# A change to a kernel

A Trainium2 kernel in raw Bass. Each change is traced through the code before it is run; then its result is given, and at the end why.

## The inputs

The reference program's inputs, by name, type and shape:

~~~text
L0_attn_x: float32 [2, 2048, 128]
L0_attn_time_decay: float32 [128]
L0_attn_time_first: float32 [128]
L0_attn_time_shift: float32 [1, 1, 128]
L0_attn_Wk: float32 [128, 128]
L0_attn_Wv: float32 [128, 128]
L0_attn_Wr: float32 [128, 128]
L0_attn_Wck: float32 [512, 128]
L0_attn_Wcv: float32 [128, 512]
L0_attn_Wcr: float32 [128, 128]
L0_attn_ln1_w: float32 [128]
L0_attn_ln1_b: float32 [128]
L0_attn_ln2_w: float32 [128]
L0_attn_ln2_b: float32 [128]
L0_ffn_w1_w: float32 [512, 128]
L0_ffn_w1_s: float32 [512]
L0_ffn_w2_w: float32 [512, 128]
L0_ffn_w2_s: float32 [512]
L0_ffn_h1_w: float32 [512, 512]
L0_ffn_h1_s: float32 [512]
L0_ffn_h2_w: float32 [512, 512]
L0_ffn_h2_s: float32 [512]
L0_ffn_w3_w: float32 [128, 512]
L0_ffn_w3_s: float32 [128]
L1_attn_W_in: float32 [128, 512]
L1_attn_conv_w: float32 [4, 1, 256]
L1_attn_conv_b: float32 [256]
L1_attn_W_x: float32 [256, 96]
L1_attn_W_dt: float32 [64, 256]
L1_attn_b_dt: float32 [256]
L1_attn_A_log: float32 [256, 16]
L1_attn_D: float32 [256]
L1_attn_W_out: float32 [256, 128]
L1_ffn_gate_w: float32 [128, 8]
L1_ffn_gate_b: float32 [8]
L1_ffn_w1: float32 [8, 128, 512]
L1_ffn_w3: float32 [8, 128, 512]
L1_ffn_w2: float32 [8, 512, 128]
~~~

## The kernel

This version passes the check below. Parts that the changes do not touch are left out, as marked.

~~~python
from contextlib import ExitStack, contextmanager
import concourse.bass as bass
from concourse import mybir
F32 = mybir.dt.float32
BF16 = mybir.dt.bfloat16
F16 = mybir.dt.float16
ALU = mybir.AluOpType
ACT = mybir.ActivationFunctionType
AX = mybir.AxisListType
P = 128
B = 2
T = 2048
N = 512
NT = T // N
FFN = 512
FC = FFN // P
INTER = 256
CB = INTER // P
DST = 16
DTR = 64
TAPS = 4
E = 8
# ... lines 23 to 28 stand in the diff
    ("time_first", 1), ("time_shift", 1), ("ln1_w", 1), ("ln1_b", 1), ("ln2_w", 1), ("ln2_b", 1),
    ("w1_s", FC), ("w2_s", FC), ("h1_s", FC), ("h2_s", FC), ("w3_s", 1),
    ("conv_w", TAPS * CB), ("conv_b", CB), ("b_dt", CB), ("D", CB), ("A_log", CB * DST), ("gate_b", E),
):
    VECS[_name] = NV
    NV += _count
# ... lines 35 to 41 stand in the diff
    with ctx:
        def sb(name, shape, dt=F32, scope=ctx):
            return scope.enter_context(nc.sbuf_tensor(name, shape, dt))
        def sem(name):
            return ctx.enter_context(nc.semaphore(name))
        X = sb("X", [P, B, T])
        vec = sb("vec", [P, NV])
        const = sb("const", [P, 3, P])
        ident, centre, ones = const[:, 0, :], const[:, 1, :], const[:, 2, :]
# ... lines 51 to 56 left out
        gatew = sb("gatew", [P, E])
        small = sb("small", [P, 8])
        eps_c, eps2_c, one_p_ts, one_m_ts, ts_m_b, zero_c = (small[:, i:i + 1] for i in range(6))
# ... lines 60 to 68 left out
        convw = sb("convw", [P, CB, TAPS, P])
        xn3 = sb("xn3", [P, N + TAPS - 1])
        h3 = sb("h3", [P, CB, N])
        sgate3 = sb("sgate3", [P, CB, N])
        with ExitStack() as mem12:
            XA = sb("XA", [P, B, T], scope=mem12)
# ... lines 75 to 81 left out
            G.X, G.XA, G.G2, G.vec, G.const, G.ident, G.centre = (
                X, XA, G2, vec, const, ident, centre)
            G.ones, G.sel, G.attw, G.cvw, G.ternw, G.hidw, G.w3w = (
                ones, sel, attw, cvw, ternw, hidw, w3w)
            G.ssmw, G.win, G.wx, G.wout, G.dtw, G.gatew, G.eps_c = (
                ssmw, win, wx, wout, dtw, gatew, eps_c)
# ... lines 88 to 93 left out
            G.dt_w, G.moe_w13, G.moe_w2, G.gate_w, G.consts, G.selectors, G.iota_c = (
                dt_w, moe_w13, moe_w2, gate_w, consts, selectors, iota_c)
# ... lines 96 to 101 stand in the diff
                return finish(nc, ctx, XA, outT)
            phase_ffn(nc, G)
        G.moe_hi = sb("moe_hi", [P, PIECES, 2 * FFN], F16)
        G.moe_lo = sb("moe_lo", [P, PIECES, 2 * FFN], F16)
# ... lines 106 to 110 left out
        else:
            finish(nc, ctx, X, outT)
def finish(nc, ctx, src, outT):
    done = ctx.enter_context(nc.semaphore("out_done"))
# ... lines 115 to 127 left out
def phase_time_mix(nc, G):
    vec, X, XA, G2, col, ds = G.vec, G.X, G.XA, G.G2, G.col, G.ds
    mem = ExitStack()
    with mem:
        def sb(name, shape, dt=F32):
            return mem.enter_context(nc.sbuf_tensor(name, shape, dt))
        sq = sb("sq1", [P, B, N])
        lnv = sb("lnv1", [P, B, 2 * N])
        rstd = sb("rstd1", [P, B, 2 * N])
        xn = sb("xn1", [P, 2, B, N])
# ... lines 138 to 157 left out
        S = mem.enter_context(semaphores_of_phase(nc, "tm_", names))
# ... lines 159 to 178 left out
        def _(pe):
# ... lines 180 to 182 left out
            def centre(t):
                if t >= 1:
                    pe.wait_ge(G.x_loaded, t * 16)
                for b in range(B):
                    if t == 0:
                        pe.wait_ge(S[f"x_row{b}"], 16)
                    if t >= 1:
                        pe.wait_ge(S["ln1"], at(t - 1, b))
                    if t >= 3:
                        pe.wait_ge(S["scaled2"], at(t - 3, b))
                    nc.tensor.matmul(C[b][:], G.centre, X[:, b, ds(t)], start=True, stop=True).then_inc(S["centred"], 1)
            def variance(t):
                for b in range(B):
                    pe.wait_ge(S["squared"], at(t, b))
                    if t >= 2:
                        pe.wait_ge(S["gate"], at(t - 1, b))
                    nc.tensor.matmul(variance_bank(t, b)[:], G.ones, sq[:, b, :], start=True, stop=True)\
                      .then_inc(S["variance"], 1)
# ... lines 201 to 270 left out
        def _(act):
# ... lines 272 to 276 left out
            def square(t):
                for b in range(B):
                    act.wait_ge(S["centred"], at(t, b))
                    if t >= 3:
                        act.wait_ge(S["variance2"], at(t - 3, b))
                    nc.scalar.activation(sq[:, b, :], C[b][:], ACT.Square).then_inc(S["squared"], 1)
            def inverse_roots(t):
                for b in range(B):
# ... lines 285 to 287 left out
                    nc.scalar.activation(lnv[:, b, N:2 * N], bank[:], ACT.Ln, bias=G.eps2_c,
                                         scale=1.0 + EPS).then_inc(S["logs"], 1)
# ... lines 290 to 316 left out
            def value_weights(t):
                for b in range(B):
# ... lines 319 to 321 left out
                    nc.scalar.activation(wv[:, b, :], dd[:, b, :], ACT.Sigmoid, scale=-1.0,
                                         bias=col("time_first")).then_inc(S["vweight"], 1)
# ... lines 324 to 363 left out
        def _(dve):
# ... lines 365 to 382 left out
            def normalise(t):
                for b in range(B):
                    dve.wait_ge(S["rstd"], at(t, b))
                    if t >= 2:
                        dve.wait_ge(S["added"], at(t - 2, b))
                    nc.vector.tensor_tensor(xn[:, t % 2, b, :], C[b][:], rstd[:, b, 0:N], ALU.mult).then_inc(S["xn"], 1)
                    if t >= 1:
                        dve.wait_ge(S["carried"], t)
                    nc.vector.scalar_tensor_tensor(out=run[:, b, 0, 1:N + 1], in0=C[b][:], scalar=col("ln1_w"),
                                                   in1=rstd[:, b, N:2 * N], op0=ALU.mult,
                                                   op1=ALU.mult).then_inc(S["ln1"], 1)
# ... lines 394 to 500 left out
def phase_ffn(nc, G):
    vec, X, XA, G2, col, ds = G.vec, G.X, G.XA, G.G2, G.col, G.ds
# ... lines 503 to 505 left out
    with mem:
        def sb(name, shape, dt=F32):
            return mem.enter_context(nc.sbuf_tensor(name, shape, dt))
# ... lines 509 to 511 left out
        relu = sb("relu2", [P, 2, N])
# ... lines 513 to 515 left out
        sq = sb("sq2", [P, B, N])
        lnv = rstd = sq
# ... lines 518 to 539 left out
        Y = [mem.enter_context(nc.psum_tensor(f"pY2_{b}", [P, N], F32)) for b in range(B)]
# ... lines 541 to 552 left out
        S = mem.enter_context(semaphores_of_phase(nc, "ffn_", names))
# ... lines 554 to 558 left out
        GROUPS = 2 * B * FC
# ... lines 560 to 610 left out
                nc.tensor.matmul(Y[b][:], G.ones, sq[:, b, :], start=True, stop=True).then_inc(S["varianceC"], 1)
# ... lines 612 to 718 left out
            nc.tensor.matmul(R[0][:], G.centre, X[:, 0, 0:N], start=True, stop=True).then_inc(G.ssm["centred"], 1)
# ... lines 720 to 723 left out
            nc.tensor.matmul(R[3][:], G.ones, z[:, 0, :], start=True, stop=True).then_inc(G.ssm["variance"], 1)
# ... lines 725 to 738 left out
        def _(act):
            def square(b, src, done, ready, count, scale=1.0):
                act.wait_ge(ready, count)
                nc.scalar.activation(sq[:, b, :], src[:], ACT.Square, scale=scale).then_inc(done, 1)
            def inverse_root(b, src, variance, log, done, count):
                act.wait_ge(variance, count)
                nc.scalar.activation(lnv[:, b, :], src[:], ACT.Ln, bias=G.eps_c).then_inc(log, 1)
                act.wait_ge(log, count)
                nc.scalar.activation(rstd[:, b, :], lnv[:, b, :], ACT.Exp, scale=-0.5).then_inc(done, 1)
# ... lines 748 to 821 left out
            def body(t, first, last_):
# ... lines 823 to 825 left out
                for b in range(B):
                    for f in range(FC):
# ... lines 828 to 831 left out
                        nc.scalar.activation(silu[:, i % 2, :], R[2 * (i % 2)][:], ACT.Silu,
                                             scale=col("w1_s", f)).then_inc(S["silus"], 1)
# ... lines 834 to 906 left out
        def _(dve):
# ... lines 908 to 912 left out
            def scale(b, src, ready, done, count, dst, factor=1.0):
# ... lines 914 to 1025 left out
            def body(t, first, last_):
# ... lines 1027 to 1049 left out
                for g in range(GROUPS):
                    layer, b, o = group(g)
                    staged, high, low, hi, lo, factor = ((S["gelu1"], S["gelu1_high"], S["gelu1_low"], B_hi, B_lo, G1S),
# ... lines 1053 to 1086 left out
            nc.vector.tensor_tensor(G.xn3[:, TAPS - 1:], R[0][:], mix[:, 0, :], ALU.mult).then_inc(G.ssm["normed"], 1)
# ... lines 1088 to 1103 left out
def is_last(t, b):
    return isinstance(t, int) and t == NT - 1 and b == B - 1
# ... lines 1106 to 1112 left out
def phase_ssm(nc, G):
    vec, X, col, ds = G.vec, G.X, G.col, G.ds
    mem = ExitStack()
    BC = 2 * DST
    LAG = 3
    RING = 4
    with mem:
        def sb(name, shape, dt=F32):
            return mem.enter_context(nc.sbuf_tensor(name, shape, dt))
        negA = sb("negA3", [P, CB, DST])
        wsum = sb("wsum3", [P, CB])
        sq = sb("sq3", [P, B, N])
        lnv = rstd = sq
        convw = G.convw
        xn = [G.xn3, sb("xn3_1", [P, N + TAPS - 1])]
# ... lines 1128 to 1132 left out
        split = sb("split3", [3 * BC, B, N], BF16)
# ... lines 1134 to 1145 left out
        Q = [mem.enter_context(nc.psum_tensor(f"pQ3_{i}", [P, N], F32)) for i in range(2)]
        S = G.ssm
# ... lines 1148 to 1161 left out
            return bcastB(n) if c else DD[:, 0, :]
        def piece(t, b, k):
# ... lines 1164 to 1169 stand in the diff
        def _(sp):
            sp.dma_start(G.gatew[:, :], G.gate_w).then_inc(G.gate_loaded, 16)
            w2 = G.moe_w2.rearrange("p (e u) m -> p e (u m)", e=E // 2)
            for i in range(PIECES):
                if i >= 2:
                    sp.wait_ge(S["w_low"], i - 1)
# ... lines 1176 to 1178 left out
        def _(pe):
            def prep(t, b, step):
                if step == 0:
                    wait_past(pe, S["relu"], chunk(t, b, 0) - 1)
                    wait_past(pe, S["scaledC"], at(t, b) - 3)
                    nc.tensor.matmul(Q[0][:], G.centre, X[:, b, ds(t)], start=True, stop=True)\
                      .then_inc(S["centred"], 1)
                elif step == 1:
                    pe.wait_ge(S["squared"], at(t, b))
                    wait_past(pe, S["logC"], at(t, b) - 3)
                    nc.tensor.matmul(Q[1][:], G.ones, sq[:, b, :], start=True, stop=True).then_inc(S["variance"], 1)
                elif step in (2, 3, 4, 5):
                    c, half_ = divmod(step - 2, 2)
                    if step == 2:
                        pe.wait_ge(S["normed"], at(t, b))
# ... lines 1194 to 1196 left out
                    if half_:
                        last.then_inc(S["conv"], 1)
                elif step == 6:
                    for c in range(CB):
                        pe.wait_ge(S["parked"], chunk(t, b, c))
                        nc.tensor.matmul(Q[c][:], G.win[:, (CB + c) * P:(CB + c + 1) * P], xn[b][:, TAPS - 1:],
                                         start=True, stop=True).then_inc(S["projected"], 1)
                elif step in (7, 8):
# ... lines 1205 to 1207 left out
                    for c in range(CB):
                        last = nc.tensor.matmul(Q[q][0:hi - lo, :], G.wx[:, c, lo:hi], h[b][:, c, :],
                                                start=c == 0, stop=c == CB - 1)
                    last.then_inc(S["xproj"], 1)
                elif step == 9:
                    pe.wait_ge(S["ts_in"], at(t, b))
                    pe.wait_ge(S["whole"], at(t, b))
# ... lines 1215 to 1221 stand in the diff
                    for c in range(CB):
                        last = nc.tensor.matmul(Q[0][:], G.wout[:, c, :], ygate[:, c, :],
                                                start=c == 0, stop=c == CB - 1)
                    last.then_inc(S["down"], 1)
                elif step == 1:
                    pe.wait_ge(S["squaredC"], at(t, b))
                    nc.tensor.matmul(Q[1][:], G.ones, sq[:, b, :], start=True, stop=True)\
                      .then_inc(S["varianceC"], 1)
# ... lines 1230 to 1241 left out
            def body(t, b):
                for n in range(DST):
                    if n == 0:
                        pe.wait_ge(S["split3"], at(t, b))
                    wait_past(pe, S["scan"], state(t, b, n) - 2)
                    nc.tensor.matmul(bcastB(n), G.sel[:, n, :], split[:, b, :], start=True, stop=True)\
                      .then_inc(S["bcastB"], 1)
                    wait_past(pe, S["c_in"], state(t, b, n) - 1)
                    nc.tensor.matmul(CC[:], G.sel[:, DST + n, :], split[:, b, :],
                                     start=True, stop=True).then_inc(S["bcastC"], 1)
                    if n < LAG and not is_first(t, b):
# ... lines 1253 to 1258 stand in the diff
                        accumulate(t, b, n - LAG)
            PE_PREP, PE_TAIL = (0, 1, 2, 3, 4, 5, 6, 8, 9, 10), (12, 14)
# ... lines 1261 to 1277 left out
        def _(act):
            def inverse_root(variance, log, done, t, b):
                act.wait_ge(variance, at(t, b))
                nc.scalar.activation(lnv[:, b, :], Q[1][:], ACT.Ln, bias=G.eps_c).then_inc(log, 1)
                act.wait_ge(log, at(t, b))
                nc.scalar.activation(rstd[:, b, :], lnv[:, b, :], ACT.Exp, scale=-0.5).then_inc(done, 1)
            def prep(t, b, step):
                if step == 0:
                    act.wait_ge(S["centred"], at(t, b))
                    nc.scalar.activation(sq[:, b, :], Q[0][:], ACT.Square).then_inc(S["squared"], 1)
# ... lines 1288 to 1295 left out
                elif step == 4:
                    act.wait_ge(S["parked"], chunk(t, b, CB - 1))
                    nc.scalar.activation(h[b][:, :, :], h[b][:, :, :], ACT.Silu).then_inc(S["h"], 1)
                    for c in range(CB):
                        act.wait_ge(S["projected"], chunk(t, b, c))
                        nc.scalar.activation(sgate[b][:, c, :], Q[c][:], ACT.Silu).then_inc(S["gates"], 1)
                    act.preload_act_table_set("natural_log_exp_and_others")
                elif step == 5:
                    act.wait_ge(S["xproj"], chunk(t, b, 0))
                    wait_past(act, S["bcastC"], state(t, b, 0) - 1 - DST)
                    nc.scalar.activation(split[:, b, :], Q[1][0:3 * BC, :], ACT.Copy).then_inc(S["split1"], 1)
                    nc.scalar.activation(rest[:, b, :], Q[1][0:3 * BC, :], ACT.Copy).then_inc(S["whole"], 1)
                elif step == 6:
                    act.wait_ge(S["xproj"], chunk(t, b, 1))
                    nc.scalar.activation(tsb[:, b, :], Q[0][0:DTR, :], ACT.Copy).then_inc(S["ts_in"], 1)
                elif step == 7:
                    act.wait_ge(S["rest1"], at(t, b))
                    nc.scalar.activation(split[0:2 * BC, b, :], rest[0:2 * BC, b, :], ACT.Copy).then_inc(S["split2"], 1)
                    for c in range(CB):
                        act.wait_ge(S["dt_in"], chunk(t, b, c))
                        wait_past(act, S["dBu"], state(t, b, 0) - 1 - DST)
                        nc.scalar.activation(dtu[:, b, c, :], Q[c][:], ACT.Abs, bias=col("b_dt", c))\
                          .then_inc(S["magnitude"], 1)
                        nc.scalar.activation(dt[:, b, c, :], Q[c][:], ACT.Relu, bias=col("b_dt", c))\
                          .then_inc(S["relu"], 1)
                elif step == 8:
                    act.wait_ge(S["magnitude"], chunk(t, b, CB - 1))
                    nc.scalar.activation(dtu[:, b, :, :], dtu[:, b, :, :], ACT.Exp, scale=-1.0).then_inc(S["expm"], 1)
# ... lines 1324 to 1331 stand in the diff
                elif step == 1:
                    inverse_root(S["varianceC"], S["logC"], S["rstdC"], t, b)
            def decay(t, b, n):
                wait_past(act, S["scan"], slot_before(t, b, n))
                for c in range(CB):
                    last = nc.scalar.activation(dA[:, slot(b, n), c, :], dt[:, b, c, :], ACT.Exp,
                                                scale=negA[:, c, n:n + 1])
                last.then_inc(S["dA"], 1)
            def body(t, b):
                for n in range(DST):
# ... lines 1342 to 1346 left out
                    nc.scalar.activation(csb[:, slot(b, n), 0, :], CC[:], ACT.Copy).then_inc(S["c_in"], 1)
                    if n + 1 < DST:
# ... lines 1349 to 1354 stand in the diff
                        split_weights(t, b, (2, 7).index(n))
            def split_weights(t, b, k):
                act.wait_ge(S[f"w_in{k}"], at(t, b) * 16)
                nc.scalar.activation(G.moe_hi[:, piece(t, b, k), :].rearrange("p a m -> p (a m)"), raw[:, k, :], ACT.Copy,
                                     scale=WS).then_inc(S["w_high"], 1)
                nc.scalar.activation(raw[:, k, :], raw[:, k, :], ACT.Copy, scale=WS).then_inc(S["w_scaled"], 1)
            ACT_PREP, ACT_TAIL = (0, 1, 4, 5, 6, 8, 9, 10, 11, 12), (13, 14)
            act.preload_act_table_set("natural_log_exp_and_others")
            nc.scalar.activation(negA[:, :, :].rearrange("p c n -> p (c n)"),
                                 vec[:, VECS["A_log"]:VECS["A_log"] + CB * DST], ACT.Exp).then_inc(S["logA"], 1)
            act.wait_ge(S["xproj"], 1)
            nc.scalar.activation(tsb[:, 0, :], Q[0][0:DTR, :], ACT.Copy).then_inc(S["ts_in"], 1)
            act.wait_ge(S["xproj"], 2)
            nc.scalar.activation(split[:, 0, :], Q[1][0:3 * BC, :], ACT.Copy).then_inc(S["split1"], 1)
            nc.scalar.activation(rest[:, 0, :], Q[1][0:3 * BC, :], ACT.Copy).then_inc(S["whole"], 1)
            for c in range(CB):
                act.wait_ge(S["dt_in"], c + 1)
                nc.scalar.activation(dtu[:, 0, c, :], YB[c][:], ACT.Abs, bias=col("b_dt", c)).then_inc(S["magnitude"], 1)
# ... lines 1373 to 1379 left out
        def _(pool):
            def prep(t, b, step):
# ... lines 1382 to 1385 left out
                elif step == 1:
                    pool.wait_ge(S["split2"], at(t, b))
                    nc.gpsimd.tensor_tensor(split[0:BC, b, :], rest[0:BC, b, :], split[0:BC, b, :], ALU.subtract)\
                      .then_inc(S["split3"], 1)
# ... lines 1390 to 1397 left out
            def tail(t, b, step):
                if step == 0:
                    pool.wait_ge(S["y"], chunk(t, b, CB - 1))
                    wait_past(pool, S["down"], at(t, b) - 1)
                    nc.gpsimd.tensor_tensor(ygate[:, :, :], h[b][:, :, :], sgate[b][:, :, :], ALU.mult)\
                      .then_inc(S["ygated"], 1)
                elif step == 1:
# ... lines 1405 to 1410 stand in the diff
                for n in range(DST):
                    pool.wait_ge(S["scan"], state(t, b, n))
# ... lines 1413 to 1415 left out
                                            csb[:, slot(b, n), :, :].to_broadcast([P, CB, N]), ALU.mult)\
                      .then_inc(S["prod"], 1)
# ... lines 1418 to 1423 stand in the diff
                        split_weights(t, b, (4, 8).index(n))
            def split_weights(t, b, k):
                pool.wait_ge(S["w_scaled"], 2 * at(t, b) - 1 + k)
                nc.gpsimd.tensor_tensor(G.moe_lo[:, piece(t, b, k), :].rearrange("p a m -> p (a m)"), raw[:, k, :],
                                        G.moe_hi[:, piece(t, b, k), :].rearrange("p a m -> p (a m)"), ALU.subtract)\
                  .then_inc(S["w_low"], 1)
# ... lines 1430 to 1433 left out
        def _(dve):
            def prep(t, b):
                dve.wait_ge(S["rstd"], at(t, b))
                if not is_start(t):
                    nc.vector.tensor_copy(xn[b][:, 0:TAPS - 1], xn[b][:, N:N + TAPS - 1]).then_inc(S["halo"], 1)
                    dve.wait_ge(S["halo"], at(t, b) - B)
                nc.vector.tensor_tensor(xn[b][:, TAPS - 1:], Q[0][:], rstd[:, b, :], ALU.mult)\
                  .then_inc(S["normed"], 1)
            def tail(t, b, step):
# ... lines 1443 to 1447 left out
                elif step == 1:
                    dve.wait_ge(S["rstdC"], at(t, b))
                    wait_past(dve, S["addedC"], at(t, b) - B)
                    nc.vector.tensor_tensor(scaled[:, b, :], Q[0][:], rstd[:, b, :], ALU.mult)\
                      .then_inc(S["scaledC"], 1)
# ... lines 1453 to 1513 left out
def phase_moe(nc, G):
    vec, X, ds = G.vec, G.X, G.ds
    mem = ExitStack()
    TC = N // P
    GROUPS = NT * B
    CHUNKS = GROUPS * TC
# ... lines 1520 to 1533 left out
    with mem:
        def sb(name, shape, dt=F32):
            return mem.enter_context(nc.sbuf_tensor(name, shape, dt))
# ... lines 1537 to 1546 left out
        ones16 = sb("ones16_4", [P, P], F16)
        ident16 = sb("ident16_4", [P, P], F16)
        later = sb("later4", [P, P], F16)
# ... lines 1550 to 1556 stand in the diff
        logits = sb("logits4", [P, E, CHUNKS])
        best = sb("best4", [P, 2, CHUNKS])
# ... lines 1559 to 1604 left out
        scaled = sq
        total = hid[:, :, :].rearrange("p r (j d) -> p r j d", j=TC)
# ... lines 1607 to 1609 left out
        scale = sb("scale4", [P, CHUNKS])
        R1 = mem.enter_context(nc.psum_tensor("pR1_4", [P, 2, N], F32))
# ... lines 1612 to 1618 stand in the diff
        listed_soon, listed_late = Y[:, 0, 0:2 * SOON], Y[:, 1, 0:2 * LATE]
        names = ("lanes lanes_in consts "
                 "centred squared variance logs rstd normed xn_high xn_low scores turned rows_out rows_out2 rows_in0 rows_in1 "
# ... lines 1622 to 1624 left out
                 "gathered0 gathered1 gathered2 gathered3 gathered4 gathered5 gathered6 gathered7 scattered0 scattered1 scattered2 scattered3 x_turned x_in up silus hidden hid_high hid_low down y_out "
                 "back0 back1 back2 back3 back4 back5 back6 back7 summed minus squaredC weighted logC rstdC scale scaledC turnedC addedC stored").split()
        S = mem.enter_context(semaphores_of_phase(nc, "moe_", names))
        block = mem.enter_context(nc.Block())
        def tile_of(i):
# ... lines 1630 to 1635 stand in the diff
            for i in range(GROUPS):
                sp.wait_ge(S["rows_out"], i + 1)
                sp.wait_ge(S["rows_out2"], min(i + 1, GROUPS - 2))
                sp.dma_start(by_part[:, slab(i), :], xt[:, i % 2, :, :]).then_inc(S[f"rows_in{i % 2}"], 16)
# ... lines 1640 to 1642 left out
            for i in range(GROUPS):
                sp.dma_start(back[:, :, slab(i), :], by_pair[:, :, slab(i), :]).then_inc(S[f"back{i}"], 16)
            for i in range(GROUPS):
                b, t = tile_of(i)
                sp.wait_ge(S["addedC"], i + 1)
                sp.dma_start(G.outT[:, b, t], X[:, b, t]).then_inc(S["stored"], 16)
            sp.wait_ge(S["stored"], GROUPS * 16)
        @block.tensor
        def _(pe):
            def product(out, w_hi, w_lo, x_hi, x_lo, start, stop):
                nc.tensor.matmul(out, w_hi, x_hi, start=start, stop=False)
                nc.tensor.matmul(out, w_hi, x_lo, start=False, stop=False)
# ... lines 1655 to 1700 stand in the diff
            nc.tensor.matmul(XG[:, 1, 0:E * CHUNKS], later[:, :], flat, start=True, stop=False)
            pe.wait_ge(S["so_far"], 1)
            nc.tensor.matmul(counts, ones16[:, :], so_far[:, :, CHUNKS - 1], start=True, stop=True)\
              .then_inc(S["counted"], 1)
            nc.tensor.matmul(XG[:, 1, 0:E * CHUNKS], ones16[:, :], flat_so_far, start=False, stop=True)\
# ... lines 1706 to 1744 left out
            def down(n, e):
# ... lines 1746 to 1759 left out
                last.then_inc(S["down"], 1)
# ... lines 1761 to 1765 left out
            for n in range(UNITS):
                i, u = divmod(n, 2)
# ... lines 1768 to 1771 left out
                if n >= LAG:
                    down(n - LAG, es[(n - LAG) // 2])
            for n in range(UNITS - LAG, UNITS):
                down(n, es[n // 2])
            for i in range(GROUPS):
                pe.wait_ge(S["scaledC"], i + 1)
                if i >= 2:
                    pe.wait_ge(S["addedC"], i - 1)
                for j in range(TC):
                    last = nc.tensor.matmul(R1[:, i % 2, j * P:(j + 1) * P], scaled[:, i % 2, j * P:(j + 1) * P], G.ident,
                                            start=True, stop=True)
                last.then_inc(S["turnedC"], 1)
# ... lines 1784 to 1820 stand in the diff
            nc.scalar.activation(ratio[:, :], gap[:, :], ACT.Exp).then_inc(S["ratio"], 1)
            act.wait_ge(S["ratio"], 1)
            nc.scalar.activation(logs2[:, :], ratio[:, :], ACT.Ln, bias=1.0).then_inc(S["logs2"], 1)
            act.wait_ge(S["logs2"], 1)
            nc.scalar.activation(share[:, :], logs2[:, :], ACT.Exp, scale=-1.0).then_inc(S["share"], 1)
            act.wait_ge(S["hot_col"], 1)
            nc.scalar.activation(hot_soon[:, :, 1, :], hot_soon[:, :, 0, :], ACT.Identity, scale=part_f[:, 0:1])\
              .then_inc(S["hot_part"], 1)
            for q in range(QUARTERS):
                k = slice(q * QP, (q + 1) * QP)
                act.wait_ge(S["hot_col"], q + 2)
                nc.scalar.activation(hot_late[:, k, 1, :], hot_late[:, k, 0, :], ACT.Identity, scale=part_f[:, 0:1])\
                  .then_inc(S["hot_part"], 1)
            def hid_high(n):
                act.wait_ge(S["hidden"], n + 1)
                if n >= HR:
                    act.wait_ge(S["down"], n - HR + 1)
                nc.scalar.activation(hid_hi[:, n % HR, :], hid[:, n % HR, :], ACT.Copy).then_inc(S["hid_high"], 1)
            def put_y(i):
                act.wait_ge(S["down"], 2 * i + 2)
                if i >= YR:
                    act.wait_ge(S[f"scattered{i % YR}"], 32 * (i // YR))
                nc.scalar.activation(y[:, i % YR, :, :].rearrange("p r d -> p (r d)"), Y[:, i % 2, 0:2 * P], ACT.Copy,
                                     scale=1.0 / WS).then_inc(S["y_out"], 1)
            for n in range(UNITS):
# ... lines 1846 to 1849 left out
                nc.scalar.activation(silu[:, u, :], R1[:, u, :], ACT.Silu, scale=1.0 / WS).then_inc(S["silus"], 1)
# ... lines 1851 to 1858 left out
            def spread(i):
                act.wait_ge(S["minus"], i + 1)
                for j in range(TC):
                    c = i * TC + j
                    last = nc.scalar.activation(xn[:, i % 2, j * P:(j + 1) * P], total[:, i % 4, j, :], ACT.Square,
                                                bias=minus[:, c:c + 1], accum_out=var[:, c:c + 1])
                last.then_inc(S["squaredC"], 1)
            def inverse_spread(i):
                act.wait_ge(S["weighted"], i + 1)
                nc.scalar.activation(var[:, slab(i)], var[:, slab(i)], ACT.Ln, bias=G.eps_c, scale=1.0 / P)\
                  .then_inc(S["logC"], 1)
                act.wait_ge(S["logC"], i + 1)
                nc.scalar.activation(var[:, slab(i)], var[:, slab(i)], ACT.Exp, scale=-0.5).then_inc(S["rstdC"], 1)
            for i in range(GROUPS + 1):
                if i < GROUPS:
# ... lines 1874 to 1877 left out
        def _(pool):
            nc.gpsimd.iota(lanes[:, :], [[1, P]], base=0, channel_multiplier=0)
            nc.gpsimd.iota(part[:, :], [[0, 1]], base=0, channel_multiplier=1)
            nc.gpsimd.iota(spare[:, :], [[P, COLS]], base=P * PAIRS + PAIRS, channel_multiplier=1).then_inc(S["lanes"], 1)
            for i in range(GROUPS):
# ... lines 1883 to 1889 stand in the diff
                    pool.wait_ge(S["x_turned"], i - GR + 1)
                for r in range(2):
# ... lines 1892 to 1895 left out
            for r in range(2):
                pool.wait_ge(S[f"rows_in{r}"], GROUPS // 2 * 16)
# ... lines 1898 to 1912 left out
            for i in range(GROUPS):
                pool.wait_ge(S["scale"], i + 1)
                if i >= 2:
                    pool.wait_ge(S["turnedC"], i - 1)
                for j in range(TC):
                    c = i * TC + j
                    last = nc.gpsimd.tensor_scalar(scaled[:, i % 2, j * P:(j + 1) * P], total[:, i % 4, j, :],
                                                   minus[:, c:c + 1], scale[:, c:c + 1], ALU.add, ALU.mult)
                last.then_inc(S["scaledC"], 1)
        @block.vector
        def _(dve):
# ... lines 1924 to 1935 left out
            nc.vector.tensor_scalar(later[:, :], lane_f[:, :], part_f[:, 0:1], -1.0, ALU.is_le, ALU.mult)\
              .then_inc(S["consts"], 1)
# ... lines 1938 to 1958 stand in the diff
                return v.unsqueeze(1).to_broadcast([P, E, CHUNKS])
            def last_expert(v):
                return v.rearrange("p e c -> p c e")
            dve.wait_ge(S["scores"], GROUPS)
            nc.vector.tensor_tensor(logits[:, :, :], scores, gate_b, ALU.add).then_inc(S["logits"], 1)
            dve.wait_ge(S["logits"], 1)
            nc.vector.tensor_reduce(best[:, 0, :], last_expert(logits[:, :, :]), AX.X, ALU.max).then_inc(S["best1"], 1)
# ... lines 1966 to 1971 left out
            nc.vector.tensor_reduce(first[:, :], last_expert(equal[:, :, :]), AX.X, ALU.max).then_inc(S["first1"], 1)
# ... lines 1973 to 1979 left out
            nc.vector.tensor_reduce(best[:, 1, :], last_expert(logits[:, :, :]), AX.X, ALU.max).then_inc(S["best2"], 1)
            dve.wait_ge(S["best2"], 1)
            nc.vector.tensor_tensor(gap[:, :], best[:, 1, :], best[:, 0, :], ALU.subtract).then_inc(S["gap"], 1)
# ... lines 1983 to 1987 left out
            nc.vector.tensor_reduce(first[:, :], last_expert(equal[:, :, :]), AX.X, ALU.max).then_inc(S["first2"], 1)
# ... lines 1989 to 2146 left out
                nc.vector.tensor_tensor(X[:, b, t], X[:, b, t], R1[:, i % 2, :], ALU.add).then_inc(S["addedC"], 1)
# ... lines 2148 to 2209 left out
~~~

## The check

Each version is built for the chip and then run in the instruction-level simulator with its race detector on. The run must end, and the outputs must be finite and agree with the reference within bounds. A version can fail by a data race, a semaphore race, a deadlock, NaN or inf, wrong values, a read of memory that it has not written, or a refusal by the build. The simulator fills memory that was never written with NaN and refuses most reads of bytes that still belong to an earlier tile.

## Change 1, to the kernel above

~~~diff
--- before.py
+++ after.py
@@ -23,6 +23,7 @@
 EPS = 1e-5
 WS = 64.0
 PIECES = E + E // 2
+EARLY = 6
 VECS = {}
 NV = 0
 for _name, _count in (
@@ -35,7 +36,8 @@
 SSM_NAMES = ("logA wsum wmean wcentred carry0 centred squared variance logs rstd normed halo conv parked projected gates "
          "h xproj ts_in split1 whole rest1 split2 split3 dt_in magnitude expm log1p relu "
          "dt dtu bcastB bcastC dA c_in dBu scan kept prod acc y ygated "
-         "down squaredC varianceC logC rstdC scaledC addedC w_in0 w_in1 w_high w_scaled w_low").split()
+         "down squaredC varianceC logC rstdC scaledC addedC w_in0 w_in1 w_high w_scaled w_low "
+         "next_centred next_squared next_parked next_variance next_logs next_rstd next_normed").split()
 def build(nc, xT, vecs, att_w, cv_w, tern_w, hid_w, w3_w, ssm_w, dt_w, moe_w13, moe_w2, gate_w, consts, selectors, iota_c, outT,
           last_phase=4):
     ctx = ExitStack()
@@ -96,6 +98,9 @@
             G.outT = (
                 outT)
             G.convw, G.xn3, G.h3, G.sgate3 = convw, xn3, h3, sgate3
+            by_block = convw[:, :, :, :].rearrange("p c k m -> p c (k m)")
+            places = [w[:, c, :] for w in (by_block, h3, sgate3) for c in range(CB)]
+            G.normed = [places[i % EARLY] for i in range(NT * B)]
             G.ssm = mem23.enter_context(semaphores_of_phase(nc, "ssm_", SSM_NAMES))
             phase_time_mix(nc, G)
             if last_phase == 1:
@@ -1164,6 +1169,8 @@
             return bass.ds((t * B + b) * 2 + k, 1)
         def splits(t):
             return not (isinstance(t, int) and t == NT - 1)
+        def is_final(t):
+            return isinstance(t, int) and t == NT - 1
         def prepared(t, b):
             return NT * B if isinstance(t, int) and t == NT - 1 else at(t, b) + B
         @block.sync
@@ -1215,7 +1222,27 @@
                     for c in range(CB):
                         nc.tensor.matmul(Q[c][:], G.dtw[:, c * P:(c + 1) * P], tsb[:, b, :],
                                          start=True, stop=True).then_inc(S["dt_in"], 1)
+            def next_stage(n):
+                i, step = divmod(n, 2)
+                if step == 0:
+                    pe.wait_ge(S["addedC"], i + 1)
+                    if i == 0:
+                        pe.wait_ge(S["relu"], NT * B * CB)
+                        pe.wait_ge(S["scaledC"], NT * B - 2)
+                    else:
+                        pe.wait_ge(S["next_parked"], i)
+                        pe.wait_ge(S["next_squared"], i)
+                    nc.tensor.matmul(Q[0][:], G.centre, X[:, i % B, (i // B) * N:(i // B + 1) * N], start=True, stop=True)\
+                      .then_inc(S["next_centred"], 1)
+                else:
+                    pe.wait_ge(S["next_squared"], i + 1)
+                    if i >= 1:
+                        pe.wait_ge(S["next_logs"], i)
+                    nc.tensor.matmul(Q[1][:], G.ones, sq[:, i % 2, :], start=True, stop=True)\
+                      .then_inc(S["next_variance"], 1)
             def tail(t, b, step):
+                if is_final(t):
+                    pe.wait_ge((S["next_parked"], S["next_logs"])[step], EARLY)
                 if step == 0:
                     pe.wait_ge(S["relu"], prepared(t, b) * CB)
                     pe.wait_ge(S["ygated"], at(t, b))
@@ -1253,6 +1280,8 @@
                         accumulate(*before(t, b), DST - LAG + n)
                     if not is_last(t, b) and n in PE_PREP:
                         prep(*after(t, b), PE_PREP.index(n))
+                    if is_last(t, b) and n < 2 * EARLY:
+                        next_stage(n)
                     if not is_first(t, b) and n in PE_TAIL:
                         tail(*before(t, b), PE_TAIL.index(n))
                     if n >= LAG:
@@ -1324,8 +1353,27 @@
                 elif step == 9:
                     act.wait_ge(S["expm"], at(t, b))
                     nc.scalar.activation(dtu[:, b, :, :], dtu[:, b, :, :], ACT.Ln, bias=1.0).then_inc(S["log1p"], 1)
+            def next_stage(n):
+                i, step = divmod(n, 2)
+                if step == 0:
+                    act.wait_ge(S["next_centred"], i + 1)
+                    if i == 0:
+                        act.wait_ge(S["split3"], NT * B)
+                        act.wait_ge(S["scaledC"], NT * B - 2)
+                    if i >= 2:
+                        act.wait_ge(S["next_normed"], i - 1)
+                        act.wait_ge(S["ygated"], NT * B - 1)
+                    nc.scalar.activation(sq[:, i % 2, :], Q[0][:], ACT.Square).then_inc(S["next_squared"], 1)
+                    nc.scalar.activation(G.normed[i], Q[0][:], ACT.Copy).then_inc(S["next_parked"], 1)
+                else:
+                    act.wait_ge(S["next_variance"], i + 1)
+                    nc.scalar.activation(sq[:, i % 2, :], Q[1][:], ACT.Ln, bias=G.eps_c).then_inc(S["next_logs"], 1)
+                    act.wait_ge(S["next_logs"], i + 1)
+                    nc.scalar.activation(sq[:, i % 2, :], sq[:, i % 2, :], ACT.Exp, scale=-0.5).then_inc(S["next_rstd"], 1)
             def tail(t, b, step):
                 if step == 0:
+                    if is_final(t):
+                        act.wait_ge(S["next_normed"], EARLY)
                     act.wait_ge(S["split3"], prepared(t, b))
                     act.wait_ge(S["down"], at(t, b))
                     nc.scalar.activation(sq[:, b, :], Q[0][:], ACT.Square).then_inc(S["squaredC"], 1)
@@ -1349,6 +1397,8 @@
                         decay(t, b, n + 1)
                     if not is_last(t, b) and n in ACT_PREP:
                         prep(*after(t, b), ACT_PREP.index(n))
+                    if is_last(t, b) and n < 2 * EARLY:
+                        next_stage(n)
                     if not is_first(t, b) and n in ACT_TAIL:
                         tail(*before(t, b), ACT_TAIL.index(n))
                     if splits(t) and n in (2, 7):
@@ -1405,6 +1455,10 @@
                     pool.wait_ge(S["scaledC"], at(t, b))
                     nc.gpsimd.tensor_tensor(X[:, b, ds(t)], X[:, b, ds(t)], scaled[:, b, :], ALU.add)\
                       .then_inc(S["addedC"], 1)
+            def next_normalise(i):
+                pool.wait_ge(S["next_parked"], i + 1)
+                pool.wait_ge(S["next_rstd"], i + 1)
+                nc.gpsimd.tensor_tensor(G.normed[i], G.normed[i], sq[:, i % 2, :], ALU.mult).then_inc(S["next_normed"], 1)
             def keep(t, b, n):
                 nc.gpsimd.tensor_copy(carry[:, b, n, :], hs[:, slot(b, n), :, N - 1]).then_inc(S["kept"], 1)
             def body(t, b):
@@ -1418,6 +1472,8 @@
                     keep(t, b, n)
                     if not is_last(t, b) and n in (9, 11, 12, 13):
                         prep(*after(t, b), (9, 11, 12, 13).index(n))
+                    if is_last(t, b) and n % 2 == 0 and 0 < n <= 2 * EARLY:
+                        next_normalise(n // 2 - 1)
                     if not is_first(t, b) and n in (2, 15):
                         tail(*before(t, b), (2, 15).index(n))
                     if splits(t) and n in (4, 8):
@@ -1550,7 +1606,8 @@
         keep = sb("keep4", [P, E, CHUNKS], F16)
         rev = sb("rev4", [P, E])
         sq = sb("sq4", [P, 2, N])
-        lnv, rstd, xn = G.h3, G.sgate3, G.convw[:, :, :, :].rearrange("p c k m -> p c (k m)")
+        lnv = rstd = sq
+        xn = G.convw[:, :, :, :].rearrange("p c k m -> p c (k m)")
         xn_hi = sb("xn_hi4", [P, 2, N], F16)
         xn_lo = sb("xn_lo4", [P, 2, N], F16)
         xt = sb("xt4", [P, 2, TC, 2 * P], F16)
@@ -1612,7 +1669,7 @@
         R3 = mem.enter_context(nc.psum_tensor("pR3_4", [P, 2, N], F32))
         XG = mem.enter_context(nc.psum_tensor("pX4", [P, 2, N], F32))
         Y = mem.enter_context(nc.psum_tensor("pY4", [P, 2, N], F32))
-        turns = R3[:, :, :].rearrange("p b n -> p (b n)").rearrange("p (j m) -> p j m", j=TC)
+        turns = [w[:, :, :].rearrange("p b n -> p (b n)").rearrange("p (j m) -> p j m", j=TC) for w in (R3, Y)]
         scores = XG[:, 0, 0:CHUNKS * E].rearrange("p (c e) -> p e c", e=E)
         rank = XG[:, 1, 0:E * CHUNKS].rearrange("p (e c) -> p e c", e=E)
         counts = R1[:, 0, 0:E]
@@ -1630,6 +1687,8 @@
             return i % B, ds(i // B)
         def slab(i):
             return slice(i * TC, (i + 1) * TC)
+        def late(i):
+            return i - EARLY
         @block.sync
         def _(sp):
             by_part = rows.rearrange("(p c) d -> p c d", c=CHUNKS)
@@ -1655,46 +1714,43 @@
                 return nc.tensor.matmul(out, w_lo, x_hi, start=False, stop=stop)
             def centre(i):
                 b, t = tile_of(i)
-                if i >= 2:
-                    pe.wait_ge(S["normed"], i - 1)
                 nc.tensor.matmul(R1[:, i % 2, :], G.centre, X[:, b, t], start=True, stop=True).then_inc(S["centred"], 1)
             def variance(i):
-                pe.wait_ge(S["squared"], i + 1)
-                if i >= 2:
-                    pe.wait_ge(S["logs"], i - 1)
-                nc.tensor.matmul(Y[:, i % 2, :], G.ones, sq[:, i % 2, :], start=True, stop=True)\
+                pe.wait_ge(S["squared"], late(i) + 1)
+                if late(i) >= 1:
+                    pe.wait_ge(S["logs"], late(i))
+                nc.tensor.matmul(XG[:, 1, :], G.ones, sq[:, i % 2, :], start=True, stop=True)\
                   .then_inc(S["variance"], 1)
             def score(i):
-                pe.wait_ge(S["normed"], i + 1)
+                if late(i) >= 0:
+                    pe.wait_ge(S["normed"], late(i) + 1)
                 for j in range(TC):
                     c = i * TC + j
-                    last = nc.tensor.matmul(XG[:, 0, c * E:(c + 1) * E], xn[:, i % 2, j * P:(j + 1) * P], G.gatew[:, :],
+                    last = nc.tensor.matmul(XG[:, 0, c * E:(c + 1) * E], G.normed[i][:, j * P:(j + 1) * P], G.gatew[:, :],
                                             start=True, stop=True)
                 last.then_inc(S["scores"], 1)
             def turn(i):
                 pe.wait_ge(S["xn_low"], i + 1)
-                if i >= 1:
-                    pe.wait_ge(S["rows_out"], i)
-                    pe.wait_ge(S["rows_out2"], min(i, GROUPS - 2))
+                if i >= 2:
+                    pe.wait_ge(S["rows_out"], i - 1)
+                    pe.wait_ge(S["rows_out2"], i - 1)
                 for j in range(TC):
                     for w, half_ in ((0, xn_hi), (1, xn_lo)):
-                        last = nc.tensor.matmul(turns[:, j, w * P:(w + 1) * P], half_[:, i % 2, j * P:(j + 1) * P],
+                        last = nc.tensor.matmul(turns[i % 2][:, j, w * P:(w + 1) * P], half_[:, i % 2, j * P:(j + 1) * P],
                                                 ident16[:, :], start=True, stop=True)
                 last.then_inc(S["turned"], 1)
-            centre(0)
-            centre(1)
-            variance(0)
+            centre(EARLY)
+            centre(EARLY + 1)
             pe.wait_ge(S["consts"], 1)
             pe.wait_ge(G.gate_loaded, 16)
             for i in range(GROUPS):
-                if i + 1 < GROUPS:
-                    variance(i + 1)
-                if i + 2 < GROUPS:
-                    centre(i + 2)
                 score(i)
+                if i < 2:
+                    variance(EARLY + i)
                 if i >= 1:
                     turn(i - 1)
             turn(GROUPS - 1)
+            pe.wait_ge(S["rows_out"], GROUPS)
             pe.wait_ge(S["chosen"], 1)
             flat = chosen[:, :, :].rearrange("p e c -> p (e c)")
             flat_so_far = so_far[:, :, :].rearrange("p e c -> p (e c)")
@@ -1784,37 +1840,37 @@
         @block.scalar
         def _(act):
             def square(i):
-                act.wait_ge(S["centred"], i + 1)
-                if i >= 2:
-                    act.wait_ge(S["variance"], i - 1)
+                act.wait_ge(S["centred"], late(i) + 1)
                 nc.scalar.activation(sq[:, i % 2, :], R1[:, i % 2, :], ACT.Square).then_inc(S["squared"], 1)
             def inverse_root(i):
-                act.wait_ge(S["variance"], i + 1)
-                nc.scalar.activation(lnv[:, i % 2, :], Y[:, i % 2, :], ACT.Ln, bias=G.eps_c).then_inc(S["logs"], 1)
-                act.wait_ge(S["logs"], i + 1)
-                if i >= 2:
-                    act.wait_ge(S["normed"], i - 1)
+                act.wait_ge(S["variance"], late(i) + 1)
+                nc.scalar.activation(lnv[:, i % 2, :], XG[:, 1, :], ACT.Ln, bias=G.eps_c).then_inc(S["logs"], 1)
+                act.wait_ge(S["logs"], late(i) + 1)
                 nc.scalar.activation(rstd[:, i % 2, :], lnv[:, i % 2, :], ACT.Exp, scale=-0.5).then_inc(S["rstd"], 1)
             def high(i):
-                act.wait_ge(S["normed"], i + 1)
+                if late(i) >= 0:
+                    act.wait_ge(S["normed"], late(i) + 1)
                 if i >= 2:
                     act.wait_ge(S["turned"], i - 1)
-                nc.scalar.activation(xn_hi[:, i % 2, :], xn[:, i % 2, :], ACT.Copy).then_inc(S["xn_high"], 1)
+                nc.scalar.activation(xn_hi[:, i % 2, :], G.normed[i], ACT.Copy).then_inc(S["xn_high"], 1)
             def put_rows(i):
                 act.wait_ge(S["turned"], i + 1)
                 if i >= 2:
                     act.wait_ge(S[f"rows_in{i % 2}"], 16 * (i // 2))
                 most = TC // 2 if i < GROUPS - 2 else TC
-                nc.scalar.activation(xt[:, i % 2, 0:most, :], turns[:, 0:most, :], ACT.Copy).then_inc(S["rows_out"], 1)
+                nc.scalar.activation(xt[:, i % 2, 0:most, :], turns[i % 2][:, 0:most, :], ACT.Copy)\
+                  .then_inc(S["rows_out"], 1)
             act.preload_act_table_set("natural_log_exp_and_others")
-            square(0)
-            for i in range(GROUPS):
-                inverse_root(i)
-                if i + 1 < GROUPS:
-                    square(i + 1)
+            high(0)
+            square(EARLY)
+            high(1)
+            inverse_root(EARLY)
+            square(EARLY + 1)
+            for i in range(2, GROUPS):
+                put_rows(i - 2)
+                if i == 2:
+                    inverse_root(EARLY + 1)
                 high(i)
-                if i >= 2:
-                    put_rows(i - 2)
             put_rows(GROUPS - 2)
             put_rows(GROUPS - 1)
             act.wait_ge(S["gap"], 1)
@@ -1883,7 +1939,7 @@
                 pool.wait_ge(S["xn_high"], i + 1)
                 if i >= 2:
                     pool.wait_ge(S["turned"], i - 1)
-                nc.gpsimd.tensor_tensor(xn_lo[:, i % 2, :], xn[:, i % 2, :], xn_hi[:, i % 2, :], ALU.subtract)\
+                nc.gpsimd.tensor_tensor(xn_lo[:, i % 2, :], G.normed[i], xn_hi[:, i % 2, :], ALU.subtract)\
                   .then_inc(S["xn_low"], 1)
             def gather(i):
                 if i >= GR:
@@ -1938,21 +1994,20 @@
             dve.wait_ge(S["consts"], 1)
             nc.vector.tensor_scalar(part_f[:, :], part_f[:, :], 1.0, None, ALU.add).then_inc(S["lanes_in"], 1)
             def normalise(i):
-                dve.wait_ge(S["rstd"], i + 1)
-                if i >= 2:
-                    dve.wait_ge(S["scores"], i - 1)
-                    dve.wait_ge(S["xn_low"], i - 1)
-                nc.vector.tensor_tensor(xn[:, i % 2, :], R1[:, i % 2, :], rstd[:, i % 2, :], ALU.mult)\
+                dve.wait_ge(S["rstd"], late(i) + 1)
+                dve.wait_ge(S["scores"], late(i) + 1)
+                dve.wait_ge(S["xn_low"], late(i) + 1)
+                nc.vector.tensor_tensor(G.normed[i], R1[:, i % 2, :], rstd[:, i % 2, :], ALU.mult)\
                   .then_inc(S["normed"], 1)
             def put_rows(i):
                 dve.wait_ge(S["turned"], i + 1)
                 if i >= 2:
                     dve.wait_ge(S[f"rows_in{i % 2}"], 16 * (i // 2))
-                nc.vector.tensor_copy(xt[:, i % 2, TC // 2:, :], turns[:, TC // 2:, :]).then_inc(S["rows_out2"], 1)
-            for i in range(GROUPS):
-                normalise(i)
-                if i >= 2:
-                    put_rows(i - 2)
+                nc.vector.tensor_copy(xt[:, i % 2, TC // 2:, :], turns[i % 2][:, TC // 2:, :]).then_inc(S["rows_out2"], 1)
+            for i in range(EARLY):
+                put_rows(i)
+                if i < 2:
+                    normalise(EARLY + i)
             gate_b = vec[:, VECS["gate_b"]:VECS["gate_b"] + E].unsqueeze(2).to_broadcast([P, E, CHUNKS])
             rev_all = rev[:, :].unsqueeze(2).to_broadcast([P, E, CHUNKS])
             def over_experts(v):
~~~

### Trace

1. Hunks in order.
   - `EARLY = 6`.
   - Seven `next_*` names join `SSM_NAMES`.
   - `G.normed` is eight entries over six [P,512] places: convw c0, c1, h3 c0, c1, sgate3 c0, c1. Entries 6 and 7 reuse places 0 and 1.
   - SSM: `is_final`; PE `next_stage` on Q[0], Q[1] and sq; final-tail waits; ACT `next_stage`; ACT tail wait; pool `next_normalise` at n = 2, 4, ..., 12.
   - MoE: `lnv = rstd = sq`; `turns` becomes a pair (R3, Y); `late(i)`; variance moves to XG[:,1]; only groups 6 and 7 are normalised here; loops on PE, ACT, pool and DVE are rewritten, and a wait `rows_out >= GROUPS` is added.

2. Shapes and names. `by_block[:, c, :]` is 4*128 = 512 columns, and h3 and sgate3 rows are 512. All three tensors come from the outer scope, so they outlive the SSM phase. SSM semaphores go from 54 to 61. Other phases' lists are partly left out, so the total cannot be formed. SBUF does not grow.

3. X tiles. `next_stage` reads tile (i%2, i//2) after `addedC >= i + 1`, which is the order of at(t,b) = 2t+b+1. For i=5 that is tile (2,1), count 6, incremented by pool's tail in body(3,0) at n=15. All six are available in body(3,1). The order matches and no count lies in the future.

4. First writes of Q and sq in body(3,1). Is anyone still reading Q[0]? PE waits `relu >= 16` (prep of (3,1) finished) and `scaledC >= 6` (tail (2,1) finished). Q[1] is written at n=1 after `next_squared >= 1`, behind ACT's own `scaledC >= 6`, which follows logC 6. sq[:,0] and sq[:,1] were last read by DVE's `normed` 8 and `scaledC` 6. ACT waits `split3 >= 8` and `scaledC >= 6`, and split3 8 lies downstream of normed 8 through conv, h, xproj and split1. Both are free.

5. Steady trips. i=0: centre at n=0, then Square to sq[0] and Copy to normed[0]. n=1: variance to Q[1], then Ln over sq[0] after `next_variance >= 1`, which covers PE's read of sq[0]; Exp in place after `next_logs >= 1`. i=1: PE waits `next_parked >= 1` and `next_squared >= 1` before rewriting Q[0]; the second variance waits `next_logs >= 1`. i=2 on ACT: `next_normed >= 1` covers pool's read of sq[0]. i=5 waits `next_normed >= 4`, covering sq[1] of i=3. The ring of two sq slots holds.

6. Places overwritten. normed[0] and [1] cover the conv weights; their last matmuls belong to prep (3,1), before split3 8. normed[2] to [5] cover h3 and sgate3. Could tile (3,0) still need them? ACT waits `ygated >= 7`, and at(3,0)=7 is pool's product of h[0] and sgate[0]. The lists `h` and `sgate` are in omitted lines; by names and the b indexing, the shared ones serve b=0. y of tile (3,0) precedes ygated, so its reads are over too.

7. Does that ygated wait deadlock? ACT meets it at n=4. Pool produces ygated 7 at n=2 after y. PE finishes old accumulations at n=0..2 (indices 13, 14, 15) and begins the new sum with `accumulate(t, b, 0)` at n=3, which has to follow the reading of the old one. ACT's c_in(4) needs bcastC(4), issued after that point on PE. So y of (3,0) should be past before ACT reaches the wait. The body of `accumulate` is left out, but the reuse of the banks requires this order. Pool at n=2 needs scan 2, whose dA ACT issued at n=1. No cycle.

8. Remaining waits for a cycle. Pool n=2i+2 needs `next_rstd >= i + 1`, issued at ACT n=2i+1. ACT n=2i needs `next_normed >= i - 1`, issued at pool n=2i-2. PE n=3 needs next_squared 2 (ACT n=2) and next_logs 1 (ACT n=1). For i=5: PE 10 and 11, ACT 10 and 11, pool 12. Each wait points to earlier or equal n with its producer already issuable; the four-slot ring leaves room.

9. Final tails. PE step 0 at n=12 waits `next_parked >= 6`. Has the Square also read Q[0]? At n=11 PE already waited `next_squared >= 6`. Step 1 at n=14 waits `next_logs >= 6`. ACT's tail at n=13 waits `next_normed >= 6`, from pool n=12, before writing sq[:,0]. Closed.

10. Engine legality. Pool touches only normed and sq, both SBUF. ACT reads PSUM Q and writes SBUF. `Square`, `Copy`, `Ln` and `Exp` are run by the kernel under the one preloaded set. For the PSUM rule, the Trainium skill (PSUM page) bars two engines on one bank and quadrant at once. Q[0] is shared by PE, ACT and DVE under the waits of steps 4, 5 and 9.

11. MoE, first trips. PE: centre(6) to R1 bank 0, centre(7) to bank 1; counts 1 and 2. ACT: high(0), square(6), high(1), inverse_root(6), square(7). PE: score(0), variance(6) on squared 1, score(1), variance(7) on squared 2 and logs 1, turn(0) on xn_low 1. ACT's inverse_root(6) needs variance 1, which PE issues after score(0) without needing anything later. put_rows(0) needs turned 1; PE reaches it after variance(7), whose squared 2 and logs 1 precede put_rows(0) on ACT. No cycle. Ln and Exp overwrite sq only after `variance` and `logs` counts 1 and 2.

12. Place reuse. normalise(6) writes normed[6], which is normed[0]'s bytes. Readers were score(0), high(0) and pool's low(0). DVE waits `scores >= 1` and `xn_low >= 1`, and low(0) followed `xn_high >= 1`. normalise(7) waits 2 and 2. score(6) and high(6) wait `normed >= 1`; score(7) and high(7) wait 2. Pool's low(6) waits `xn_high >= 7`, thus after normed 1. DVE order is put_rows(0), normalise(6), put_rows(1), normalise(7); turned 2 needs only xn_low 2. No cycle with PE's score(6), which is later.

13. Turns. turn(i) for i>=2 waits rows_out and rows_out2 at i-1. i=2: 1 and 1, R3 free. i=7: 6 and 6; DVE makes exactly six rows_out2 in `range(EARLY)`, and GROUPS-2 = 6. In a pair, j 0..1 fills bank 0 (512 fp32) for ACT, j 2..3 bank 1 for DVE; groups 6 and 7 go wholly to ACT. turn(7) lives in Y, which later holds `listed_soon`: does anything rewrite it early? `pe.wait_ge(S["rows_out"], GROUPS)` now precedes that work. R3 is covered as well by count 7.

14. XG[:,1] was used for ranks and now also variance. `logs` 2 precedes rstd 2, normed 2, score(7), and DVE's logits and `chosen`, which PE waits for before the rank matmul. Scores sit in XG bank 0 while ACT reads bank 1, so there is no collision. R1's later `counts` follows the same chain.

15. Later reuse. `scaled = sq` and the scratch `xn` in `spread` come in the combining stage, after all normalised groups are consumed. Whether an omitted line waits on a MoE `normed` count or relies on the old lnv and rstd storage cannot be read. X tiles 6 and 7 are read at once in MoE; old centre(6) and centre(7) had no MoE wait for X either, so the phase boundary has to order that write.

16. Weighing. No printed access is left unordered and every changed count is reachable. The riskiest new access is ACT's copy into h3 and sgate3 during body(3,1), closed by `act.wait_ge(S["ygated"], NT * B - 1)`; next is turn(7) in Y, closed by the new rows_out wait. The remaining doubt lies in omitted lines. The forecast is a pass.

Verdict before the run: it passes the check (chance of passing: 85 in 100).

### Result

The version passed the check. It also gave the right result on a Trainium2 chip.

## Why change 1 passed

A near version failed with a data race:

~~~text
PsumBankConflict: PSUM bank conflict (core 0): DVE READ(pQ3_0) and the earlier PE WRITE(pQ3_0) both use PSUM bank 6, partitions 0-31, and nothing orders them: the earlier instruction is PE instruction #2005 and engine DVE is only synchronized with PE instructions through #1997.
Prior Instruction I-4585 :  PE Matmult wait:S[ssm_relu]>=16 out=[dt.float32@pQ3_0_set:[[512, 128], [1, 512]]] in=[dt.float32@X_set:[[4096, 128], [1, 512]], dt.float32@const_set+128:[[384, 128], [1, 128]]] start_tensor_calc=True stop_tensor_calc=True tile_size=(128, 128) tile_position=(0, 0)  update:S[ssm_next_centred]++1
[cut]
~~~

From that version to this one:

~~~diff
--- before.py
+++ after.py
@@ -1226,6 +1226,8 @@
                 i, step = divmod(n, 2)
                 if step == 0:
+                    pe.wait_ge(S["addedC"], i + 1)
                     if i == 0:
                         pe.wait_ge(S["relu"], NT * B * CB)
+                        pe.wait_ge(S["scaledC"], NT * B - 2)
                     else:
                         pe.wait_ge(S["next_parked"], i)
~~~

The change starts extra centre matmuls in the last SSM tile, and they reuse `Q[0]`. The easiest place to break is the first one. DVE's final-step read, `nc.vector.tensor_tensor(scaled[:, b, :], Q[0][:], rstd[:, b, :], ALU.mult)` for tile (2,1), carries scaledC count 6. PE issued that tile's down product in the previous body, and its own prior wait `relu` >= 16 says nothing about this read. It covers only the preparation of (3,1).

The near version shows the gap. Its message prints a PE Matmult with `wait:S[ssm_relu]>=16` and update `ssm_next_centred`, writing `pQ3_0` in bank 6, against a DVE read of the same bank that nothing orders. The DVE instruction is not named; it is likely the scaledC read. In this version `pe.wait_ge(S["scaledC"], NT * B - 2)` waits for 6, exactly that read. The rule of one engine per bank and quadrant comes from the message and the PSUM page.

The other added line, `pe.wait_ge(S["addedC"], i + 1)`, is only 1 at i = 0, so it does not cover count 6. It orders PE's read of X after Pool's add, up to 6 at i = 5. What happens with only that line missing is not run.

Later trips wait for `next_parked` and `next_squared` before `Q[0]` is rewritten.

The trace in hindsight. The forecast was right. Step 4 decided it: it asked who still reads `Q[0]` and closed it with `scaledC >= 6`. Step 3 closed the X reads.

Step 4 is false in "sq[:,0] and sq[:,1] were last read by DVE's `normed` 8 and `scaledC` 6". Both of those read sq[:,1]. The last reader of sq[:,0] is scaledC 5, since tail (2,0) follows relu 14; that of sq[:,1] is scaledC 6. ACT's wait for 6 covers both.

Step 7 rested on the left-out body of `accumulate`, step 6 on the names of `h` and `sgate`, step 15 on unseen lines. The pass settles these doubts for the simulator, and the correct result on the chip agrees.

To carry over. When early work for the next phase borrows a PSUM bank inside the last tile, list every engine's last reader of that bank, including delayed tail steps, and check that the first new write waits for each count or for one that lies downstream of it. Check separately the wait for its input data.
